# A change to a kernel

A Trainium2 kernel in raw Bass. Each change is traced through the code before it is run; then its result is given, and at the end why.

## The inputs

From the reference program:

~~~python
kernel_name = 'mk_macaron_d4_jaxref_r8_cdd0c4'
~~~

The reference program's inputs, by name, type and shape:

~~~text
L0_attn_x: float32 [16, 256, 128]
L0_attn_wq: float32 [128, 128]
L0_attn_bq: float32 [128]
L0_attn_wk: float32 [128, 128]
L0_attn_bk: float32 [128]
L0_attn_wv: float32 [128, 128]
L0_attn_bv: float32 [128]
L0_attn_wo: float32 [128, 128]
L0_attn_bo: float32 [128]
L0_ffn_router_w: float32 [128, 8]
L0_ffn_router_b: float32 [8]
L0_ffn_w1: float32 [8, 128, 1024]
L0_ffn_b1: float32 [8, 1024]
L0_ffn_w2: float32 [8, 512, 128]
L0_ffn_b2: float32 [8, 128]
L1_attn_Wq: float32 [128, 128]
L1_attn_Wk: float32 [128, 128]
L1_attn_Wv: float32 [128, 128]
L1_attn_Wo: float32 [128, 128]
L1_attn_bo: float32 [128]
L1_ffn_router_w: float32 [64, 128]
L1_ffn_w_gate: float32 [64, 128, 96]
L1_ffn_w_up: float32 [64, 128, 96]
L1_ffn_w_down: float32 [64, 96, 128]
L1_ffn_ws_gate_up: float32 [128, 192]
L1_ffn_ws_down: float32 [96, 128]
L2_attn_W_Q: float32 [128, 1024]
L2_attn_W_K: float32 [128, 1024]
L2_attn_W_V: float32 [128, 1024]
L2_attn_W_fc: float32 [1024, 128]
L2_attn_gamma: float32 [128]
L2_attn_beta: float32 [128]
L2_ffn_Wr: float32 [48, 128]
L2_ffn_W1: float32 [48, 4, 128, 128]
L2_ffn_b1: float32 [48, 4, 128]
L2_ffn_W2: float32 [48, 4, 128, 32]
L2_ffn_b2: float32 [48, 4, 32]
L3_attn_W_q: float32 [128, 128]
L3_attn_W_k: float32 [128, 128]
L3_attn_W_v: float32 [128, 128]
L3_attn_W_o: float32 [128, 128]
L3_ffn_w1_w: float32 [512, 128]
L3_ffn_w1_s: float32 [512]
L3_ffn_w2_w: float32 [512, 128]
L3_ffn_w2_s: float32 [512]
L3_ffn_h1_w: float32 [512, 512]
L3_ffn_h1_s: float32 [512]
L3_ffn_h2_w: float32 [512, 512]
L3_ffn_h2_s: float32 [512]
L3_ffn_w3_w: float32 [128, 512]
L3_ffn_w3_s: float32 [128]
~~~

## The kernel

This version passes the check below. Parts that the changes do not touch are left out, as marked.

~~~python
from contextlib import ExitStack, contextmanager
import concourse.bass as bass
from concourse import mybir
F32 = mybir.dt.float32
BF16 = mybir.dt.bfloat16
U32 = mybir.dt.uint32
ALU = mybir.AluOpType
ACT = mybir.ActivationFunctionType
AX = mybir.AxisListType
P = 128
D = 128
B, N = 16, 256
TOKENS = B * N
TILES = TOKENS // P
CT = 4
CW = CT * P
CHUNKS = TILES // CT
class Signal:
    def __init__(self, sem, ahead):
        self.sem = sem
        self.ahead = ahead
    def past(self, n):
        return n + 1 + self.ahead
# ... lines 24 to 32 left out
    def sig(self, name, ahead=0):
        s = Signal(self.ctx.enter_context(self.nc.semaphore(self.prefix + name)), ahead)
        self.made.append(s)
        return s
# ... lines 37 to 42 left out
    def sb(self, name, shape, dt=F32):
        return self.ctx.enter_context(self.nc.sbuf_tensor(self.prefix + name, shape, dt))
# ... lines 45 to 60 left out
def rows(t, first, count=1):
    return t[:, bass.ds(first, count), :]
class Core:
    def __init__(self, nc, ctx, inputs, out):
# ... lines 65 to 67 left out
        def sb(name, shape, dt=F32):
            return ctx.enter_context(nc.sbuf_tensor(name, shape, dt))
# ... lines 70 to 73 left out
        self.rstd = self.fields[:, :, D + 6]
        self.nmr = self.fields[:, :, D + 7]
        self.ident = sb("ident", [P, P])
        self.mean = sb("mean", [P, TILES])
# ... lines 78 to 91 left out
def ln_signals(s, tp_banks=2):
    s.tp_banks = tp_banks
    s.xn_ready = s.sig("xn_ready")
    s.tp_ready = s.sig("tp_ready", 2)
    s.xnt_ready = s.sig("xnt_ready", 2)
    s.scale_ready = s.sig("scale_ready")
    s.var_ready = s.sig("var_ready")
    s.tp = s.ps("tp", [P, tp_banks, CW])
def ln_scales_dve(dve, core, s, ln_eps=1e-5):
# ... lines 101 to 103 left out
    dve.tensor_tensor(t1, me, mo, ALU.subtract)
    dve.tensor_tensor(t2, core.sums[:, :, 2], core.sums[:, :, 5], ALU.add)
    dve.drain()
    dve.tensor_scalar(core.mean[:, :], t0, 0.5, None, ALU.mult)
# ... lines 108 to 112 left out
def ln_scale_pool(pool, core, s, c):
    tiles = bass.ds(c * CT, CT)
    pool.tensor_tensor(core.rstd[:, tiles], core.ln_t[:, 2, tiles], core.power[:, 0:CT],
                       ALU.pow).then_inc(s.scale_ready.sem, 1)
def ln_scales_pool(pool, core, s, chunks=range(CHUNKS)):
    if 0 in chunks:
        pool.wait_ge(s.var_ready.sem, s.var_ready.past(0))
    for c in chunks:
        ln_scale_pool(pool, core, s, c)
def ln_dve(dve, core, s, c, u, copied=None):
    dve.wait_ge(s.scale_ready.sem, s.scale_ready.past(c))
# ... lines 124 to 126 left out
    for j in range(CT):
        t = c * CT + j
        last = dve.tensor_scalar(core.xn[:, u, j, :], core.x[:, bass.ds(t, 1), :],
                                 core.mean[:, bass.ds(t, 1)], core.rstd[:, bass.ds(t, 1)],
                                 ALU.subtract, ALU.mult)
    last.then_inc(s.xn_ready.sem, 1)
def ln_pe(pe, core, s, c, u):
    pe.wait_ge(s.xn_ready.sem, s.xn_ready.past(c))
    pe.wait_ge(s.xnt_ready.sem, s.xnt_ready.past(c - s.tp_banks))
    for j in range(CT):
        last = pe.transpose(s.tp[:, u % s.tp_banks, j * P:(j + 1) * P], core.xn[:, u, j, :], core.ident[:, :])
# ... lines 138 to 141 left out
def new_sums_dve(dve, core, c, tiles=range(CT)):
    for j in tiles:
        t = c * CT + j
        last = dve.bn_stats(core.sums[:, bass.ds(t, 1), :], core.x[:, bass.ds(t, 1), :])
    return last
def each_pair(eng, first, last, body):
    assert first % 2 == 0 and last % 2 == 0
    with eng.Fori(first // 2, last // 2) as pair:
# ... lines 150 to 159 left out
GROUPS = 4
HW = DH + 1
class L0Weights:
    def __init__(self, core, s):
        w = core.w
        self.EXPERTS, _, self.WIDE = w["L0_ffn_w1"].shape
# ... lines 166 to 180 left out
        self.after = s.sb("after", [P, TILES], BF16)
        self.first = s.sb("first", [P, self.SLOTS])
        self.spare = s.sb("spare", [P, self.SLOTS])
        self.zero = s.sb("zero", [P, self.EXPERTS, TILES])
def l0_ffn(core, held, load):
    nc, w = core.nc, core.w
    EXPERTS, WIDE, HID, HB, SLOTS = held.EXPERTS, held.WIDE, held.HID, held.HB, held.SLOTS
# ... lines 188 to 191 left out
    with stage(nc) as s:
# ... lines 193 to 247 left out
        nmr_ready = s.sig("nmr_ready")
# ... lines 249 to 289 left out
        def _(sp):
# ... lines 291 to 298 left out
            sp.wait_ge(nmr_ready.sem, nmr_ready.past(0))
# ... lines 300 to 312 left out
        def _(pool):
            ln_scales_pool(pool, core, s, range(2))
# ... lines 315 to 326 left out
            ln_scales_pool(pool, core, s, range(2, CHUNKS))
# ... lines 328 to 348 left out
        def _(dve):
# ... lines 350 to 352 left out
            if load:
# ... lines 354 to 358 left out
                dve.tensor_scalar(held.first[:, :], count_i[:, 0:SLOTS], float(P), None, ALU.mult)
                dve.drain()
                dve.tensor_scalar(held.spare[:, :], held.first[:, :], held.part[:, 0:1], float(TOKENS + 1), ALU.add, ALU.add)
                dve.wait_ge(router_loaded.sem, 32)
            def shift():
                dve.wait_ge(s.scale_ready.sem, s.scale_ready.past(CHUNKS - 1))
                dve.scalar_tensor_tensor(core.nmr[:, :], core.mean[:, :], -1.0, core.rstd[:, :],
                                         ALU.mult, ALU.mult).then_inc(nmr_ready.sem, 1)
            def cut_b2():
# ... lines 368 to 370 left out
                dve.tensor_tensor(b2_rest[:, :], b2_rows[:, :], b2_cut[:, 0, :], ALU.subtract)
# ... lines 372 to 374 left out
                dve.tensor_tensor(b2_cut[:, 2, :], b2_rest[:, :], b2_cut[:, 1, :], ALU.subtract).then_inc(b2_cut_done.sem, 1)
            for c in range(CHUNKS):
                if c + 2 < CHUNKS:
                    ln_dve(dve, core, s, c + 2, c % 2)
                if c == 2:
                    shift()
# ... lines 381 to 383 left out
                dve.tensor_tensor(rows(logits, c * CT, CT), yp[:, 0, 0:CT * EXPERTS].rearrange("p (t e) -> p t e", e=EXPERTS),
# ... lines 385 to 408 left out
            dve.tensor_tensor(padded[:, :], run[:, :, TILES - 1], start[:, :], ALU.subtract)
# ... lines 410 to 418 left out
            dve.tensor_tensor(padded[:, :], pad_end[:, :], padded[:, :], ALU.subtract)
            dve.drain()
            dve.tensor_tensor(padded[:, :], padded[:, :], start[:, :], ALU.subtract)
            dve.tensor_tensor(run[:, :, :], run[:, :, :], tot[:, :, :], ALU.subtract)
# ... lines 423 to 456 left out
            dve.tensor_tensor(later[:, :, :], held.first[:, :].unsqueeze(2).to_broadcast([P, SLOTS, EXPERTS]),
# ... lines 458 to 470 left out
            def gate(i, u):
# ... lines 472 to 474 left out
                for f in range(HB):
                    cols = slice(f * P, (f + 1) * P)
# ... lines 477 to 498 left out
        def _(act):
            for c in range(CHUNKS):
                ln_act(act, core, s, c, c % 2)
            def fill_xs(i, u, half, more):
# ... lines 503 to 505 left out
                act.activation(xs[:, u, :], xg[:, one, 0:D], ACT.Identity,
                               bias=xg[:, one, D + 7:D + 8], scale=xg[:, one, D + 6:D + 7]).then_inc(xs_ready.sem, 1)
# ... lines 508 to 514 left out
            def gate(i, u):
# ... lines 516 to 518 left out
                for f in range(HB):
                    cols = slice(f * P, (f + 1) * P)
# ... lines 521 to 527 left out
            act.activation(slot_id[:, :, 0, :], slot_hot[:, :, :], ACT.Copy, scale=held.part[:, 0:1]).then_inc(part_ids.sem, 1)
# ... lines 529 to 630 left out
def l0_attn(core):
# ... lines 632 to 637 left out
    with stage(nc) as s:
        s.scale_ready = s.sig("scale_ready")
# ... lines 640 to 658 left out
        first = s.ps("first", [P, CW])
        back = s.ps("back", [P, 2, NT, P])
        cum = s.ps("cum", [P, 2, BANKS, CW])
        pq, tpl = first[:, 0:3 * P], first[:, 3 * P:4 * P]
# ... lines 663 to 668 left out
        nmr_ready = s.sig("nmr_ready")
        xn_ready = s.sig("xn_ready")
# ... lines 671 to 731 left out
        def _(dve):
            def shift(c):
                tiles = slice(c * CT, (c + 1) * CT)
                dve.wait_ge(s.scale_ready.sem, s.scale_ready.past(c))
                dve.scalar_tensor_tensor(nmr[:, tiles], core.mean[:, tiles], -1.0, core.rstd[:, tiles],
                                         ALU.mult, ALU.mult).then_inc(nmr_ready.sem, 1)
            def cut_bias():
# ... lines 739 to 742 left out
                dve.tensor_tensor(flat(bias_rest), flat(bias_row), bias_cut[:, 0, :], ALU.subtract)
# ... lines 744 to 746 left out
                dve.tensor_tensor(bias_cut[:, 2, :], flat(bias_rest), bias_cut[:, 1, :], ALU.subtract).then_inc(bias_cut_done.sem, 1)
# ... lines 748 to 775 left out
            def add(b):
                xs = rows(core.x, b * NT, NT)
# ... lines 778 to 783 left out
            shift(0)
            shift(1)
# ... lines 786 to 788 left out
            for t in range(TILES):
                if t % CT == 2 and t // CT + 2 < CHUNKS:
                    shift(t // CT + 2)
# ... lines 792 to 803 left out
        def _(act):
            def normal(t):
                if t % CT == 0:
                    act.wait_ge(nmr_ready.sem, nmr_ready.past(t // CT))
                if t >= 4:
                    act.wait_ge(turned.sem, turned.past(t - 4))
                act.activation(xn(t), core.x[:, t, :], ACT.Identity, bias=nmr[:, t:t + 1],
                               scale=core.rstd[:, t:t + 1]).then_inc(xn_ready.sem, 1)
# ... lines 812 to 826 left out
            for t in range(4):
                normal(t)
# ... lines 829 to 832 left out
            for t in range(TILES):
                if t + 4 < TILES:
                    normal(t + 4)
# ... lines 836 to 843 left out
        def _(pe):
            def turn_x(t):
                pe.wait_ge(xn_ready.sem, xn_ready.past(t))
# ... lines 847 to 897 left out
                if t % NT == 1 and t > NT:
                    turn_o(t // NT - 1)
                if t % NT == 0 and t > NT:
                    out_product(t // NT - 2)
            out_product(B - 2)
            turn_o(B - 1)
            out_product(B - 1)
def l1_ffn(core):
    nc, w = core.nc, core.w
    EXPERTS, _, F = w["L1_ffn_w_gate"].shape
    CAP = 64
# ... lines 909 to 914 stand in the diff
    GROUPS_OF = HALF * P // GROUP
    PER_TILE = P // GROUP
    LOW = -3.0e38
    TW = D + EXPERTS + 4
    I32 = mybir.dt.int32
    with stage(nc) as s:
        s.scale_ready = s.sig("scale_ready")
        s.var_ready = s.sig("var_ready")
        wr_raw = s.sb("wr_raw", [EXPERTS, D])
        wr = s.sb("wr", [P, EXPERTS])
        wsgu = s.sb("wsgu", [P, 2 * F])
# ... lines 926 to 936 left out
        bits_f = s.sb("bits_f", [P, GROUP])
        within = s.sb("within", [P, GROUP])
        weighing = s.sb("weighing", [P, P])
        grouping = s.sb("grouping", [P, PER_TILE], BF16)
        table_rows = s.sb("table_rows", [P, TILES, TW])
        xnt = s.sb("xnt_all", [P, CHUNKS, CW])
        top = s.sb("top", [P, TILES, TOP])
        top_exp = s.sb("top_exp", [P, TILES, TOP])
        rest = s.sb("rest", [P, CT, EXPERTS])
        mask = s.sb("mask", [P, HALF, 2, EXPERTS], BF16)
        wsum = s.sb("wsum", [P, TILES])
# ... lines 948 to 954 stand in the diff
        found_i = s.sb("found_i", [P, CAP], I32)
        group_i = s.sb("group_i", [P, CAP], I32)
        bit_i = s.sb("bit_i", [P, CAP, GROUP], I32)
        both = s.sb("both", [EXPERTS, 2 * CAP])
        firsts = s.sb("firsts", [EXPERTS, 3 * CAP])
        token_i = s.sb("token_i", [P, PAIRS], I32)
        lane_i = s.sb("lane_i", [P, PAIRS], I32)
        tile_i = s.sb("tile_i", [P, PAIRS], I32)
        row = s.sb("row", [P, PAIRS])
        empty = s.sb("empty", [P, PAIRS])
        from_i = s.sb("from_i", [P, PAIRS], U32)
# ... lines 966 to 974 left out
        acc = [core.x, core.all_xn, table_rows[:, :, 0:D], xnt[:, :, :].rearrange("p c (t d) -> p (c t) d", d=D)]
        tp = s.ps("tp", [P, 2, CW])
        gu = s.ps("gu", [P, 2, CW])
        ly = s.ps("ly", [P, 2, CW])
# ... lines 979 to 983 left out
        zeroed = s.sig("zeroed")
        wr_turned = s.sig("wr_turned")
        wr_kept = s.sig("wr_kept")
        nmr_ready = s.sig("nmr_ready")
        xn_ready = s.sig("xn_ready")
# ... lines 989 to 991 left out
        shifted = s.sig("shifted")
        chosen = s.sig("chosen")
        exp_done = s.sig("exp_done")
        top_shifted = s.sig("top_shifted")
        top_exp_done = s.sig("top_exp_done")
        sums_inverted = s.sig("sums_inverted")
        grouped = s.sig("grouped")
        found_ready = s.sig("found_ready")
        moved = s.sig("moved")
        firsts_ready = s.sig("firsts_ready")
        listed = s.sig("listed")
        index_ready = s.sig("index_ready")
        shared_up = s.sig("shared_up")
        silu_done = s.sig("silu_done")
        up_kept = s.sig("up_kept")
# ... lines 1007 to 1013 stand in the diff
        xt_done = s.sig("xt_done")
        xt_kept = s.sig("xt_kept", 1)
        gu_done = s.sig("gu_done")
        gated = s.sig("gated", 2)
        h_done = s.sig("h_done", 2)
        y_done = s.sig("y_done")
        y_kept = s.sig("y_kept", 2)
        acc_loaded = [s.sig(f"acc_loaded{q}") for q in range(4)]
        s.ready()
        ROWS = TOKENS + CAP
        table, sums = core.table_dram, core.acc_dram
        block = s.ctx.enter_context(nc.Block())
        def logits(c, j):
            return ly[:, c % 2, j * EXPERTS:(j + 1) * EXPERTS]
        def region_rows(b):
            return sums[b * ROWS:b * ROWS + TOKENS, :].rearrange("(p t) d -> p t d", p=P)
        @block.sync
        def _(sp):
            for t, m in ((wr_raw, "router_w"), (wsgu, "ws_gate_up"), (wsd, "ws_down")):
                sp.dma_start(t[:, :], w[f"L1_ffn_{m}"]).then_inc(w_loaded.sem, 16)
            def load(n, q):
                for t, m in ((wg, "w_gate"), (wu, "w_up"), (wd, "w_down")):
                    sp.dma_start(t[:, q, :, :], w[f"L1_ffn_{m}"].rearrange("(b n) i o -> n i b o", b=2)[bass.ds(n, 1)].rearrange("n i b o -> i (n b) o")).then_inc(ring_loaded[q].sem, 16)
# ... lines 1037 to 1055 stand in the diff
                    load(ring * RING + q + RING, q)
            for u in range(2):
                sp.wait_ge(added[u].sem, 16 * PAIRS // 2)
            for q in range(4):
                tiles = slice(q * 8, (q + 1) * 8)
                for b in range(4):
                    sp.dma_start(acc[b][:, tiles, :], region_rows(b)[:, tiles, :]).then_inc(acc_loaded[q].sem, 16)
        @block.gpsimd
        def _(pool):
            ln_scales_pool(pool, core, s, range(2))
            pool.iota(part_i[:, :], pattern=[[0, 1]], base=0, channel_multiplier=1).then_inc(counts_filled.sem, 1)
            pool.iota(base_i[:, :], pattern=[[-4 * GROUP, GROUPS_OF]], base=4 * GROUP * (TOKENS // GROUP - 1), channel_multiplier=0).then_inc(counts_filled.sem, 1)
            for j in range(GROUP):
# ... lines 1069 to 1078 stand in the diff
                pool.wait_ge(up_kept.sem, up_kept.past(c))
# ... lines 1080 to 1097 stand in the diff
                pool.indirect_dma_start(xg[:, n % RING, :], None, table,
                                        bass.IndirectOffsetOnAxis(ap=from_i[:, n:n + 1], axis=0)).then_inc(xg_loaded[n % RING].sem, 16)
            for n in range(RING):
                gather(n)
            for n in range(PAIRS):
                pool.wait_ge(y_kept.sem, y_kept.past(n))
                if n + RING < PAIRS and n > 0:
                    gather(n + RING)
                if n > 1:
                    pool.wait_ge(added[n % 2].sem, 16 * (n // 2))
                pool.indirect_dma_start(sums, bass.IndirectOffsetOnAxis(ap=to_i[:, n:n + 1], axis=0),
                                        yo[:, n % RING, :], None, compute_op=ALU.add).then_inc(added[n % 2].sem, 16)
                if n == 0:
                    gather(RING)
            for q in range(RING):
                pool.wait_ge(xg_loaded[q].sem, 16 * (PAIRS // RING))
            for u in range(2):
                pool.wait_ge(added[u].sem, 16 * PAIRS // 2)
# ... lines 1116 to 1121 stand in the diff
                dve.scalar_tensor_tensor(core.nmr[:, tiles], core.mean[:, tiles], -1.0, core.rstd[:, tiles],
                                         ALU.mult, ALU.mult).then_inc(nmr_ready.sem, 1)
            def constants():
                dve.wait_ge(counts_filled.sem, 2 + 3 * GROUP)
                dve.tensor_copy(part[:, :], part_i[:, :])
                dve.tensor_copy(base[:, :], base_i[:, :])
                dve.tensor_tensor(weighing[:, :].rearrange("p (g j) -> p g j", j=GROUP),
                                  core.ident[:, :].rearrange("p (g j) -> p g j", j=GROUP),
                                  bits_f[:, :].unsqueeze(1).to_broadcast([P, PER_TILE, GROUP]), ALU.mult)
                dve.drain()
                dve.tensor_scalar(upper[:, :], part[:, :], float(CAP), None, ALU.is_ge)
# ... lines 1133 to 1141 left out
            def choose(c):
                tiles = slice(c * CT, (c + 1) * CT)
# ... lines 1144 to 1148 left out
                    dve.match_replace(rest[:, j, :], top[:, c * CT + j, :], logits(c, j), LOW)
                lg = ly[:, c % 2, 0:CT * EXPERTS].rearrange("p (t e) -> p t e", e=EXPERTS)
                dve.tensor_tensor(table_rows[:, tiles, D:D + EXPERTS], lg, top[:, tiles, 0:1].to_broadcast([P, CT, EXPERTS]),
                                  ALU.subtract).then_inc(shifted.sem, 1)
                dve.drain()
                first = c * CT % HALF
                dve.tensor_tensor(mask[:, first:first + CT, c * CT // HALF, :], rest[:, :, :], lg, ALU.not_equal).then_inc(chosen.sem, 1)
            def largest(out, data, n):
                dve.max(out, data)
                dve.drain()
                if n < ROUNDS - 1:
# ... lines 1160 to 1172 stand in the diff
            dve.drain()
            dve.tensor_tensor(key[:, :], key[:, :], kt[:, 0, :], ALU.add)
            dve.drain()
            for r in range(ROUNDS):
                if r == 1:
                    dve.wait_ge(top_exp_done.sem, 1)
                    dve.tensor_reduce(wsum[:, :], top_exp[:, :, :], AX.X, ALU.add)
                    dve.drain()
                    dve.reciprocal(wsum[:, :], wsum[:, :])
                    dve.drain()
                    dve.tensor_scalar(table_rows[:, :, D + EXPERTS], wsum[:, :], 0.5, None, ALU.mult).then_inc(sums_inverted.sem, 1)
# ... lines 1184 to 1198 left out
            dve.tensor_scalar(found[:, :], found[:, :], later_half[:, 0:1], 0.0, ALU.subtract, ALU.max).then_inc(found_ready.sem, 1)
# ... lines 1200 to 1224 left out
            def keep(n, q, ring):
# ... lines 1226 to 1231 left out
                for b in range(2):
                    lanes = slice(b * CAP, (b + 1) * CAP)
                    last = dve.tensor_scalar(yo[lanes, q, :], ly[lanes, q % 2, 0:P], xg[lanes, q, bass.ds(e + b * PAIRS, 1)],
# ... lines 1235 to 1246 left out
            for q in range(4):
                dve.wait_ge(acc_loaded[q].sem, 64)
                c8 = slice(q * 8, (q + 1) * 8)
                dve.tensor_tensor(core.x[:, c8, :], core.x[:, c8, :], acc[1][:, c8, :], ALU.add)
                dve.tensor_tensor(acc[2][:, c8, :], acc[2][:, c8, :], acc[3][:, c8, :], ALU.add)
                dve.drain()
                dve.tensor_tensor(core.x[:, c8, :], core.x[:, c8, :], acc[2][:, c8, :], ALU.add)
                dve.drain()
                for c in (2 * q, 2 * q + 1):
                    new_sums_dve(dve, core, c)
        @block.scalar
        def _(act):
# ... lines 1259 to 1265 stand in the diff
                                          scale=core.rstd[:, t:t + 1])
                last.then_inc(xn_ready.sem, 1)
# ... lines 1268 to 1286 stand in the diff
                a = tp if c % 2 else gu
                act.wait_ge(shared_up.sem, shared_up.past(c))
                if c >= 2:
                    act.wait_ge(shared_h.sem, shared_h.past(c - 2))
                act.activation(sg[:, c % 2, :], a[0:F, 0, :], ACT.Silu).then_inc(silu_done.sem, 1)
# ... lines 1292 to 1300 stand in the diff
                    keep_shared(c - 1)
            keep_shared(CHUNKS - 1)
            def turn(n, q):
                act.wait_ge(xt_done.sem, xt_done.past(n))
                act.activation(xgt[:, q % 2, :], tp[:, 0, 0:P], ACT.Copy).then_inc(xt_kept.sem, 1)
            def gate(n, q):
                u = q % 2
                act.wait_ge(gu_done.sem, gu_done.past(n))
                act.wait_ge(h_done.sem, h_done.past(n - 2))
                act.activation(gs[:, u, :], gu[0:F, u, 0:P], ACT.Silu).then_inc(gated.sem, 1)
            turn(0, 0)
# ... lines 1312 to 1320 left out
        def _(pe):
            pe.wait_ge(w_loaded.sem, 48)
            pe.transpose(kt[:, 0, 0:EXPERTS], wr_raw[:, :], core.ident[0:EXPERTS, 0:EXPERTS]).then_inc(wr_turned.sem, 1)
            def turn_x(c):
                pe.wait_ge(xn_ready.sem, xn_ready.past(c))
                if c >= 2:
                    pe.wait_ge(xnt_ready.sem, xnt_ready.past(c - 2))
                for j in range(CT):
                    last = pe.transpose(tp[:, c % 2, j * P:(j + 1) * P], table_rows[:, c * CT + j, 0:D], core.ident[:, :])
# ... lines 1330 to 1347 left out
            def shared_down(c):
                pe.wait_ge(shared_h.sem, shared_h.past(c))
                if c >= 2:
                    pe.wait_ge(shared_kept.sem, shared_kept.past(c - 2))
                for j in range(CT):
                    last = pe.matmul(ly[:, c % 2, j * P:(j + 1) * P], hsh[:, c % 2, j * P:(j + 1) * P], wsd[:, :], start=True, stop=True)
# ... lines 1354 to 1373 left out
            pe.wait_ge(shared_kept.sem, shared_kept.past(CHUNKS - 1))
# ... lines 1375 to 1388 left out
            def down(n, q):
# ... lines 1390 to 1392 left out
                for b in range(2):
                    last = pe.matmul(ly[:, u, 0:P], hp[:, u, b * P:(b + 1) * P], wd[:, q, b, :], start=b == 0, stop=b == 1)
# ... lines 1395 to 1408 left out
def l1_attn(core):
# ... lines 1410 to 1412 left out
    with stage(nc) as s:
# ... lines 1414 to 1432 left out
        exp_done = s.sig("exp_done", 2)
# ... lines 1434 to 1451 left out
        def _(pool):
            ln_scales_pool(pool, core, s)
        @block.vector
        def _(dve):
# ... lines 1456 to 1463 left out
            def invert(c, u):
                dve.wait_ge(exp_done.sem, exp_done.past(2 * c + 1))
# ... lines 1466 to 1475 left out
            def body(c, u, ahead=2):
# ... lines 1477 to 1488 left out
                xs = rows(core.x, c * CT, CT)
# ... lines 1490 to 1502 left out
        def _(act):
            def exps(c, u):
# ... lines 1505 to 1509 left out
                last.then_inc(exp_done.sem, 1)
# ... lines 1511 to 1514 left out
                last.then_inc(exp_done.sem, 1)
# ... lines 1516 to 1532 left out
        def _(pe):
            def project(c, u):
                pe.wait_ge(s.xnt_ready.sem, s.xnt_ready.past(c))
                pe.wait_ge(exp_done.sem, exp_done.past(2 * c - 2))
                pe.matmul(kp[:, :, :].rearrange("p t n -> p (t n)"), wm["Wk"][:, :], core.xnt[:, u, :],
                          start=True, stop=True).then_inc(projected.sem, 1)
                pe.wait_ge(exp_done.sem, exp_done.past(2 * c - 1))
# ... lines 1540 to 1553 left out
            def body(c, u, ahead=2):
                pe.wait_ge(exp_done.sem, exp_done.past(2 * c))
# ... lines 1556 to 1558 left out
                pe.wait_ge(exp_done.sem, exp_done.past(2 * c + 1))
# ... lines 1560 to 1588 left out
def l2_ffn(core, held=None):
    nc, w = core.nc, core.w
    EXPERTS, S, _, _ = w["L2_ffn_W1"].shape
    K = D // S
# ... lines 1593 to 1599 left out
    GROUPS = ((0, LANES), (LANES, EXPERTS - LANES))
# ... lines 1601 to 1605 left out
    with stage(nc) as s:
        s.scale_ready = s.sig("scale_ready")
# ... lines 1608 to 1628 left out
        before = s.sb("before", [P, CAP // 2])
# ... lines 1630 to 1665 left out
        zeroed = s.sig("zeroed")
# ... lines 1667 to 1669 left out
        xn_ready = s.sig("xn_ready")
# ... lines 1671 to 1679 left out
        exp_done = s.sig("exp_done")
# ... lines 1681 to 1699 left out
        def region_rows(b):
            return sums[b * ROWS:(b + 1) * ROWS, :].rearrange("(p t) d -> p t d", p=P)
# ... lines 1702 to 1704 left out
        def _(sp):
# ... lines 1706 to 1713 left out
            for n in range(TILES // 8):
                tiles = slice(n * 8, (n + 1) * 8)
                sp.dma_start(region_rows(1)[:, tiles, :], zero[:, :, :]).then_inc(zeroed.sem, 16)
            sp.dma_start(region_rows(0), core.x[:, :, :]).then_inc(zeroed.sem, 16)
# ... lines 1718 to 1720 left out
            sp.wait_ge(xn_ready.sem, xn_ready.past(CHUNKS - 1))
# ... lines 1722 to 1726 left out
            if held:
                for (m, ob, _, _), loaded in zip(held.mats, raw_loaded):
                    sp.dma_start(raw[m][:, :, :], w[f"L3_ffn_{m}_w"].rearrange("(a p) i -> p a i", p=P)).then_inc(loaded.sem, 16)
                    with nc.allow_non_contiguous_dma("one scale a row"):
# ... lines 1731 to 1749 left out
            for q in range(4):
                tiles = slice(q * 8, (q + 1) * 8)
                sp.dma_start(core.x[:, tiles, :], region_rows(0)[:, tiles, :]).then_inc(acc_loaded[q].sem, 16)
                sp.dma_start(acc_b[:, tiles, :], region_rows(1)[:, tiles, :]).then_inc(acc_loaded[q].sem, 16)
        @block.gpsimd
        def _(pool):
            ln_scales_pool(pool, core, s, range(2))
# ... lines 1757 to 1761 left out
            ln_scales_pool(pool, core, s, range(2, CHUNKS))
            pool.wait_ge(rows_stored.sem, 16)
            pool.wait_ge(zeroed.sem, 16 * (TILES // 8 + 1))
# ... lines 1765 to 1788 left out
        def _(dve):
            def normal(c):
                dve.wait_ge(s.scale_ready.sem, s.scale_ready.past(c))
                for t in range(c * CT, (c + 1) * CT):
                    last = dve.tensor_scalar(core.all_xn[:, t, :], core.x[:, t, :], core.mean[:, t:t + 1], core.rstd[:, t:t + 1],
                                             ALU.subtract, ALU.mult)
                last.then_inc(xn_ready.sem, 1)
            def cut_b2():
# ... lines 1797 to 1799 left out
                dve.tensor_tensor(b2_rest[:, :], b2_raw[:, :], b2_cut[:, 0, :], ALU.subtract)
# ... lines 1801 to 1803 left out
                dve.tensor_tensor(b2_cut[:, 2, :], b2_rest[:, :], b2_cut[:, 1, :], ALU.subtract).then_inc(b2_cut_done.sem, 1)
# ... lines 1805 to 1821 left out
            def pick(out, va, pa, vb, pb, n):
                lanes = slice(0, n)
                dve.tensor_tensor(above[lanes, :], va, vb, ALU.is_ge)
                dve.tensor_tensor(step[lanes, :], pa, pb, ALU.subtract)
# ... lines 1826 to 1835 left out
            def sort_step(j):
# ... lines 1837 to 1847 left out
                dve.tensor_tensor(wide(step), pa, pb, ALU.subtract)
# ... lines 1849 to 1858 left out
                last = dve.tensor_tensor(half(b, 1, 1), pa, wide(step), ALU.subtract)
# ... lines 1860 to 1876 left out
            def weigh(g):
                dve.wait_ge(exp_done.sem, exp_done.past(g))
# ... lines 1879 to 1881 left out
            def place(g):
                dve.wait_ge(slots_turned.sem, slots_turned.past(g))
                first, count = GROUPS[g]
                here = slice(first, first + count)
                dve.tensor_copy(from_i[:, here], slots(g)[:, 1, 0:count])
                dve.tensor_copy(to_i[:, first:first + count:2], slots(g)[:, 1, 0:count:2])
                dve.tensor_copy(prob_s[:, here], slots(g)[:, 0, 0:count])
                dve.tensor_scalar(to_i[:, first + 1:first + count:2], slots(g)[:, 1, 1:count:2], float(ROWS), None,
                                  ALU.add).then_inc(index_ready.sem, 1)
            ln_scales_dve(dve, core, s)
            normal(0)
            normal(1)
# ... lines 1894 to 1897 left out
            for c in range(2, CHUNKS):
                normal(c)
# ... lines 1900 to 1922 left out
            for q in range(4):
                dve.wait_ge(acc_loaded[q].sem, 32)
                c8 = slice(q * 8, (q + 1) * 8)
# ... lines 1926 to 1930 left out
        def _(act):
# ... lines 1932 to 1943 left out
            if held:
                for (m, ob, _, _), loaded in zip(held.mats, raw_loaded):
                    act.wait_ge(loaded.sem, 32)
                    for o in range(ob):
                        last = act.activation(raw[m][:, o, :], raw[m][:, o, :], ACT.Copy, scale=scl[m][:, o:o + 1])
                    last.then_inc(raw_scaled.sem, 1)
                n = 0
                for m, ob, width, half in held.mats:
                    for o in range(ob if width > P else 1):
                        act.wait_ge(raw_turned.sem, raw_turned.past(n))
                        to = held.wt[m][:, 0, :].rearrange("p (q i) -> p q i", q=4) if width == P else held.wt[m][:, :, o * P:(o + 1) * P]
                        act.activation(to, hu[:, n % 2, :].rearrange("p (q i) -> p q i", q=4), ACT.Copy, scale=half).then_inc(wt_kept.sem, 1)
                        n += 1
            def exp(g):
                act.wait_ge(merged.sem, merged.past(g))
                act.activation(final[:, 0, :], final[:, 0, :], ACT.Exp, bias=big[:, 0:1], accum_out=esum[:, 0:1]).then_inc(exp_done.sem, 1)
# ... lines 1960 to 1972 left out
            def keep(n):
# ... lines 1974 to 1979 left out
                act.activation(yo[:, n % RING, :].rearrange("p (j c) -> p j c", j=S),
                               lp[:, u, :].rearrange("p (j c) -> p j c", j=S)[:, :, 0:K], ACT.Copy,
                               scale=prob_s[:, n:n + 1]).then_inc(y_kept.sem, 1)
            exp(0)
            turn(0)
            for n in range(EXPERTS):
# ... lines 1986 to 1990 left out
                if n == SECOND - 1:
                    exp(1)
            keep(EXPERTS - 1)
        @block.tensor
        def _(pe):
# ... lines 1996 to 2000 left out
            def turn_x(c):
                pe.wait_ge(xn_ready.sem, xn_ready.past(c))
# ... lines 2003 to 2007 left out
            def route(g, c):
                lanes = slice(c // 2 * LANES, (c // 2 + 1) * LANES)
# ... lines 2010 to 2056 left out
            def down(n):
# ... lines 2058 to 2061 left out
                for j in range(S):
                    first = (n * S + j) * K
                    pe.matmul(lp[:, u, j * P:(j + 1) * P], h[:, u, j, :], w2_flat[:, first:first + P], start=j == 0, stop=False)
# ... lines 2065 to 2077 left out
def l2_attn(core):
# ... lines 2079 to 2083 left out
    GROUP = PAIRS // 2
# ... lines 2085 to 2088 left out
    with stage(nc) as s:
# ... lines 2090 to 2161 left out
        def _(pool):
            ln_scales_pool(pool, core, s)
# ... lines 2164 to 2171 left out
        def _(dve):
            def normal(c, u, full):
                dve.wait_ge(s.scale_ready.sem, s.scale_ready.past(c))
                dve.wait_ge(s.tp_ready.sem, s.tp_ready.past(c - 2))
                if full:
                    dve.wait_ge(kx_done.sem, kx_done.past(4 * c - 5))
                for j in range(CT):
                    t = c * CT + j
                    last = dve.tensor_scalar(xa[:, u, j, 0:D], core.x[:, bass.ds(t, 1), :].rearrange("p a d -> p (a d)"),
                                             core.mean[:, bass.ds(t, 1)], core.rstd[:, bass.ds(t, 1)],
                                             ALU.subtract, ALU.mult)
                last.then_inc(s.xn_ready.sem, 1)
# ... lines 2184 to 2188 left out
            def divide(b, u, i):
                dve.wait_ge(share_loaded.sem, b * 32 + 32)
                for h in range(2):
                    here = slice(h * GROUP, (h + 1) * GROUP)
                    dve.tensor_tensor(qn[:, i, here, :], qt[:, u, here, i * N:(i + 1) * N], share[:, here, :],
                                      ALU.mult).then_inc(qn_ready.sem, 1)
            def add(n, i):
                for t in range(NT):
                    j = n * NT + t
                    dve.tensor_scalar(r[:, i, t, :], core.x[:, bass.ds(j, 1), :], core.mean[:, bass.ds(j, 1)],
                                      core.rstd[:, bass.ds(j, 1)], ALU.subtract, ALU.mult)
# ... lines 2200 to 2211 left out
                for t in range(NT):
                    dve.tensor_scalar(r[:, i, t, :], r[:, i, t, :], rm[:, t, 0:1], rd[:, t:t + 1], ALU.subtract, ALU.mult)
# ... lines 2214 to 2217 left out
                xs = rows(core.x, n * NT, NT)
# ... lines 2219 to 2223 left out
            normal(0, 0, False)
            dve.wait_ge(vectors_loaded.sem, 32)
            def body(c, u, before, after):
                for i in range(2):
                    b = 2 * c + i
                    invert(b)
                    if i == 0 and after:
                        normal(c + 1, 1 - u, before)
# ... lines 2232 to 2238 left out
        def _(act):
# ... lines 2240 to 2250 left out
            def keep_kx(b):
                for part, (first, banks, count) in enumerate(((0, slice(0, 2), 3), (FIRST, slice(2, 3), 2))):
                    act.wait_ge(kx_done.sem, kx_done.past(2 * b + part))
                    pairs = slice(first, first + 3 * 2 if part == 0 else PAIRS)
# ... lines 2255 to 2257 left out
                    for a in range(2):
                        rows_a = slice(a * HV, (a + 1) * HV)
# ... lines 2260 to 2298 left out
        def _(pe):
            def turn_x(c, u):
                pe.wait_ge(s.xn_ready.sem, s.xn_ready.past(c))
# ... lines 2302 to 2347 left out
            def m_products(b, h):
                pe.wait_ge(kxt_ready.sem, kxt_ready.past(2 * b + h))
                for n in range(GROUP):
                    for a in range(2):
                        rows_a = slice(a * HV, (a + 1) * HV)
# ... lines 2353 to 2375 left out
            for n in range(4):
                h, a = n // 2, n % 2
                rows_a = slice(a * HV, (a + 1) * HV)
# ... lines 2379 to 2436 left out
def l3_ffn(core, held, first, ahead=None):
# ... lines 2438 to 2440 left out
    HALF = HB // 2
# ... lines 2442 to 2444 left out
    EARLY = 2
    SCALE = 1.0 / DH ** 0.5
    with stage(nc) as s:
# ... lines 2448 to 2467 left out
        if first:
# ... lines 2469 to 2499 left out
        if not first:
# ... lines 2501 to 2507 left out
        if first:
# ... lines 2509 to 2532 left out
        if not first:
            @block.sync
            def _(sp):
                out_rows = core.out.rearrange("b (n p) d -> p (b n) d", p=P)
                for c in range(CHUNKS):
                    tiles = slice(c * CT, (c + 1) * CT)
                    sp.wait_ge(x_added.sem, x_added.past(c))
                    sp.dma_start(out_rows[:, tiles, :], core.x[:, tiles, :]).then_inc(out_stored.sem, 16)
                sp.wait_ge(out_stored.sem, 16 * CHUNKS)
        @block.gpsimd
        def _(pool):
            ln_scales_pool(pool, core, s)
            if first:
                pool.wait_ge(a_var_ready.sem, 1)
                for c in range(EARLY):
                    tiles = slice(c * CT, (c + 1) * CT)
                    pool.tensor_tensor(core.rstd[:, tiles], core.ln_t[:, 2, tiles], core.power[:, 0:CT],
                                       ALU.pow).then_inc(a_scale_ready.sem, 1)
        @block.vector
        def _(dve):
            ln_scales_dve(dve, core, s)
            ln_dve(dve, core, s, 0, 0)
            if first:
                for m in LAYERS:
# ... lines 2557 to 2559 left out
                    dve.tensor_tensor(s3, a11, a21, ALU.subtract)
                    dve.drain()
                    dve.tensor_tensor(s2, s1, a11, ALU.subtract)
                    dve.drain()
                    dve.tensor_tensor(s4, a12, s2, ALU.subtract).then_inc(mixed.sem, 1)
            def early_scales():
                tiles = slice(0, EARLY * CT)
                me, mo = core.sums[:, tiles, 1], core.sums[:, tiles, 4]
                t0, t1, t2 = (core.ln_t[:, i, tiles] for i in range(3))
                dve.tensor_tensor(t0, me, mo, ALU.add)
                dve.tensor_tensor(t1, me, mo, ALU.subtract)
                dve.tensor_tensor(t2, core.sums[:, tiles, 2], core.sums[:, tiles, 5], ALU.add)
                dve.drain()
                dve.tensor_scalar(core.mean[:, tiles], t0, 0.5, None, ALU.mult)
# ... lines 2574 to 2577 left out
            def early_normal(a, tiles=range(CT)):
# ... lines 2579 to 2581 left out
                for j in tiles:
                    t = a * CT + j
                    last = dve.tensor_scalar(xa[:, j, :], core.x[:, t, :], core.mean[:, t:t + 1], core.rstd[:, t:t + 1],
                                             ALU.subtract, ALU.mult)
                if CT - 1 in tiles:
                    last.then_inc(a_xn_ready.sem, 1)
            def early_left(a, n):
                dve.wait_ge(a_first_cut.sem, a_first_cut.past(2 * a + n))
                dve.scalar_tensor_tensor(left[n], s.tp[:, 0, :], SCALE if n else 1.0, parts[:, n, 0, :],
                                         ALU.mult, ALU.subtract).then_inc(a_left_ready.sem, 1)
            def early_last(a, n):
                dve.wait_ge(a_second_cut.sem, a_second_cut.past(2 * a + n))
                dve.tensor_tensor(parts[:, n, 2, :], left[n], parts[:, n, 1, :], ALU.subtract).then_inc(a_split_done.sem, 1)
            def early(c, k, at):
                if not first or not isinstance(c, int):
# ... lines 2597 to 2616 left out
            def layer(c, k, src):
# ... lines 2618 to 2627 left out
                dve.tensor_tensor(t2[:, :, :], wsum[:, :, :], b12, ALU.subtract).then_inc(t_ready.sem, 1)
                dve.tensor_tensor(t3[:, :, :], b22, b12, ALU.subtract).then_inc(t_ready.sem, 1)
                dve.tensor_tensor(t1[:, :, :], b12, b11, ALU.subtract).then_inc(t_ready.sem, 1)
                dve.drain()
                dve.tensor_tensor(t4[:, :, :], b21, t2[:, :, :], ALU.subtract).then_inc(t_ready.sem, 1)
# ... lines 2633 to 2655 left out
            def body(c, u, more=True):
                if more:
                    ln_dve(dve, core, s, c + 1, 1 - u)
                elif first:
# ... lines 2660 to 2668 left out
                xs = rows(core.x, c * CT, CT)
                dve.tensor_tensor(xs, xs, y[:, u, :, :], ALU.add).then_inc(x_added.sem, 1)
                if first:
# ... lines 2672 to 2677 left out
        def _(act):
# ... lines 2679 to 2682 left out
            def early_cut(a, n):
# ... lines 2684 to 2686 left out
                act.activation(parts[:, n, 0, :], s.tp[:, 0, :], ACT.Copy, scale=SCALE if n else 1.0).then_inc(a_first_cut.sem, 1)
# ... lines 2688 to 2690 left out
            def early(c, k, at):
                if not first or not isinstance(c, int):
# ... lines 2693 to 2711 left out
            def body(c, u, more=True):
# ... lines 2713 to 2717 left out
                elif first:
# ... lines 2719 to 2731 left out
        def _(pe):
# ... lines 2733 to 2748 left out
            def early(c, k, at):
                if not first or not isinstance(c, int):
# ... lines 2751 to 2771 left out
            def layer(c, k, src):
# ... lines 2773 to 2791 left out
                if first:
# ... lines 2793 to 2806 left out
            def body(c, u, more=True):
# ... lines 2808 to 2819 left out
                elif first:
# ... lines 2821 to 2836 left out
def l3_attn(core, ahead):
# ... lines 2838 to 2847 left out
    HALF = HEADS // 2
# ... lines 2849 to 2852 left out
    EARLY = 2
    T_FIRST = 2
    with stage(nc) as s:
# ... lines 2856 to 2904 left out
        exp_done = s.sig("exp_done", 2)
# ... lines 2906 to 2964 left out
        def _(pool):
            ln_scales_pool(pool, core, s, range(2))
# ... lines 2967 to 2971 left out
            ln_scales_pool(pool, core, s, range(2, CHUNKS))
            def split(c, u):
                nothing = zero[:, :].to_broadcast([P, CW])
                for n in range(2):
# ... lines 2976 to 2980 left out
                    pool.tensor_tensor(left[:, n, :], proj[:, n, :], parts[:, n, 0, :], ALU.subtract).then_inc(split_step.sem, 1)
# ... lines 2982 to 2984 left out
                    pool.tensor_tensor(parts[:, n, 2, :], left[:, n, :], parts[:, n, 1, :], ALU.subtract).then_inc(split_done.sem, 1)
            each_pair(pool, 2, CHUNKS, split)
        @block.vector
        def _(dve):
# ... lines 2989 to 2997 left out
            def split_maxima(i):
# ... lines 2999 to 3002 left out
                dve.scalar_tensor_tensor(rest[:, i, :, :], m, -1.0, m3[:, i, :, 0, :], ALU.mult, ALU.subtract)
# ... lines 3004 to 3006 left out
                dve.tensor_tensor(m3[:, i, :, 2, :], rest[:, i, :, :], m3[:, i, :, 1, :], ALU.subtract).then_inc(m3_ready.sem, 1)
# ... lines 3008 to 3013 left out
            def add(b):
                xs = rows(core.x, b * NT, NT)
# ... lines 3016 to 3059 left out
        def _(act):
            def keep(c, n):
# ... lines 3062 to 3064 left out
                act.activation(proj[:, n, :], pj[:, :], ACT.Copy, scale=1.0 / DH ** 0.5 if n else 1.0).then_inc(pj_kept.sem, 1)
            def exp(b, n):
                act.wait_ge(sc_done.sem, sc_done.past(STEPS * b + n))
                act.wait_ge(av_done.sem, av_done.past(BURSTS * b + (n - RING) // 2))
                act.activation(e[:, n % RING, :, :], sc[:, n % 2, :, :], ACT.Exp).then_inc(exp_done.sem, 1)
# ... lines 3070 to 3089 left out
            def body(c, u, before, after):
                for i in range(2):
                    b = 2 * c + i
                    prev, more = i or before, i == 0 or after
                    for n in range(STEPS):
                        exp(b, n)
# ... lines 3096 to 3114 left out
        def _(pe):
# ... lines 3116 to 3139 left out
            def key_scores(b, slot, n):
                h, k = n // 4 * QUAD + n % 2 * 2, n // 2 % 2
                pe.wait_ge(exp_done.sem, exp_done.past(STEPS * b + n - 2))
# ... lines 3143 to 3146 left out
            def values(b, u, i, m):
                quad, k = m // 2, m % 2
                half, cols = quad // 2, slice(quad % 2 * N, (quad % 2 + 1) * N)
                if quad % 2 == 0 and k == 0:
                    pe.wait_ge(ob_kept.sem, ob_kept.past(2 * b + half - 2))
                pe.wait_ge(exp_done.sem, exp_done.past(STEPS * b + 2 * m + 1))
# ... lines 3153 to 3265 left out
def begin(core):
    nc = core.nc
    with stage(nc) as s:
        PIECES = 4
# ... lines 3270 to 3274 left out
        def _(sp):
            x_rows = core.w["L0_attn_x"].rearrange("b (n p) d -> p (b n) d", p=P)
            for n in range(PIECES):
                tiles = slice(n * TILES // PIECES, (n + 1) * TILES // PIECES)
                sp.dma_start(core.x[:, tiles, :], x_rows[:, tiles, :]).then_inc(x_loaded[n].sem, 16)
# ... lines 3280 to 3295 left out
        core = Core(nc, ctx, inputs, out)
# ... lines 3297 to 3328 left out
~~~

## The check

Each version is built for the chip and then run in the instruction-level simulator with its race detector on. The run must end, and the outputs must be finite and agree with the reference within bounds. A version can fail by a data race, a semaphore race, a deadlock, NaN or inf, wrong values, a read of memory that it has not written, or a refusal by the build. The simulator fills memory that was never written with NaN and refuses most reads of bytes that still belong to an earlier tile.

## Change 1, to the kernel above

~~~diff
--- before.py
+++ after.py
@@ -909,6 +909,7 @@
     PAIRS = EXPERTS // 2
     TOP = 8
     RING = 4
+    SHARED = 3
     HALF = TILES // 2
     ROUNDS = CAP // TOP
     GROUP = 4
@@ -948,7 +949,7 @@
         sg = s.sb("sg", [F, 2, CW])
         su = s.sb("su", [F, 2, CW])
         hsh = s.sb("hsh", [F, 2, CW])
-        ysc = s.sb("ysc", [P, 2, CW])
+        ysc = s.sb("ysc", [P, SHARED, CW])
         key = s.sb("key", [P, GROUPS_OF])
         key2 = s.sb("key2", [P, CAP, GROUP])
         found = s.sb("found", [P, CAP])
@@ -1007,7 +1008,7 @@
         shared_h = s.sig("shared_h")
         shared_y = s.sig("shared_y")
         shared_kept = s.sig("shared_kept")
-        shared_added = s.sig("shared_added")
+        shared_stored = s.sig("shared_stored")
         rows_stored = s.sig("rows_stored")
         ring_loaded = [s.sig(f"ring_loaded{q}") for q in range(RING)]
         added, xg_loaded = s.pool_dmas(core)[0:2], s.pool_dmas(core)[2:2 + RING]
@@ -1037,19 +1038,20 @@
             for q in range(RING):
                 load(q, q)
             sp.wait_ge(zero_filled.sem, 2)
-            for b in range(1, 4):
+            sp.dma_start(region_rows(0), core.x[:, :, :]).then_inc(zeroed.sem, 16)
+            for b in range(2, 4):
                 for n in range(TILES // 8):
                     sp.dma_start(region_rows(b)[:, n * 8:(n + 1) * 8, :], zero[:, :, :]).then_inc(zeroed.sem, 16)
             for b in range(4):
                 sp.dma_start(sums[b * ROWS + TOKENS:(b + 1) * ROWS, :], zero[0:CAP, 0, :]).then_inc(zeroed.sem, 16)
             sp.dma_start(table[TOKENS:ROWS, :], zero[0:CAP, 0:2, :].rearrange("p a d -> p (a d)")[:, 0:TW]).then_inc(zeroed.sem, 16)
-            sp.wait_ge(exp_done.sem, exp_done.past(CHUNKS - 1))
+            sp.wait_ge(exp_done.sem, exp_done.past(1))
             sp.wait_ge(sums_inverted.sem, 1)
             sp.dma_start(table[0:TOKENS, :].rearrange("(p t) d -> p t d", p=P), table_rows[:, :, :]).then_inc(rows_stored.sem, 16)
-            for q in range(4):
-                tiles = slice(q * 8, (q + 1) * 8)
-                sp.wait_ge(shared_added.sem, shared_added.past(2 * q + 1))
-                sp.dma_start(region_rows(0)[:, tiles, :], core.x[:, tiles, :]).then_inc(zeroed.sem, 16)
+            for c in range(CHUNKS):
+                sp.wait_ge(shared_kept.sem, shared_kept.past(c))
+                sp.dma_start(region_rows(1)[:, c * CT:(c + 1) * CT, :],
+                             ysc[:, c % SHARED, :].rearrange("p (t d) -> p t d", d=D)).then_inc(shared_stored.sem, 16)
             with sp.Fori(0, PAIRS // RING - 1) as ring:
                 for q in range(RING):
                     sp.wait_ge(y_done.sem, y_done.past(ring * RING + q))
@@ -1069,10 +1071,9 @@
                 pool.memset(bits[:, j:j + 1], 1 << (GROUP - 1 - j)).then_inc(counts_filled.sem, 1)
                 pool.memset(bits_f[:, j:j + 1], float(1 << (GROUP - 1 - j))).then_inc(counts_filled.sem, 1)
                 pool.memset(within[:, j:j + 1], float(GROUP - j)).then_inc(counts_filled.sem, 1)
-            ln_scales_pool(pool, core, s, range(2, 4))
+            ln_scales_pool(pool, core, s, range(2, CHUNKS))
             pool.memset(table_rows[:, :, D + EXPERTS + 1:TW], 0.0).then_inc(zero_filled.sem, 1)
             pool.memset(zero[:, :, :], 0.0).then_inc(zero_filled.sem, 1)
-            ln_scales_pool(pool, core, s, range(4, CHUNKS))
             pool.memset(hp[:, :, :], 0.0).then_inc(hp_clear.sem, 1)
             def gate_shared(c):
                 pool.wait_ge(silu_done.sem, silu_done.past(c))
@@ -1080,18 +1081,12 @@
                 if c >= 2:
                     pool.wait_ge(shared_y.sem, shared_y.past(c - 2))
                 pool.tensor_tensor(hsh[:, c % 2, :], sg[:, c % 2, :], su[:, c % 2, :], ALU.mult).then_inc(shared_h.sem, 1)
-            def add_shared(c):
-                pool.wait_ge(shared_kept.sem, shared_kept.past(c))
-                xc = rows(core.x, c * CT, CT)
-                pool.tensor_tensor(xc, xc, ysc[:, c % 2, :].rearrange("p (a b) -> p a b", a=CT), ALU.add).then_inc(shared_added.sem, 1)
             for c in range(CHUNKS):
                 gate_shared(c)
-                if c:
-                    add_shared(c - 1)
-            add_shared(CHUNKS - 1)
             pool.wait_ge(index_ready.sem, 1)
             pool.wait_ge(rows_stored.sem, 16)
-            pool.wait_ge(zeroed.sem, 16 * (3 * TILES // 8 + 5 + 4))
+            pool.wait_ge(zeroed.sem, 16 * (2 * TILES // 8 + 5 + 1))
+            pool.wait_ge(shared_stored.sem, 16 * CHUNKS)
             def gather(n):
                 if n >= RING:
                     pool.wait_ge(y_kept.sem, y_kept.past(n - RING))
@@ -1116,6 +1111,12 @@
             s.reset_pool_dmas(pool)
         @block.vector
         def _(dve):
+            def normal(c):
+                dve.wait_ge(s.scale_ready.sem, s.scale_ready.past(c))
+                for t in range(c * CT, (c + 1) * CT):
+                    last = dve.tensor_scalar(table_rows[:, t, 0:D], core.x[:, t, :], core.mean[:, t:t + 1], core.rstd[:, t:t + 1],
+                                             ALU.subtract, ALU.mult)
+                last.then_inc(xn_ready.sem, 1)
             def shift(c):
                 tiles = slice(c * CT, (c + 1) * CT)
                 dve.wait_ge(s.scale_ready.sem, s.scale_ready.past(c))
@@ -1160,13 +1161,16 @@
                     dve.match_replace(data, out, data, 0.0)
                     dve.drain()
             ln_scales_dve(dve, core, s)
-            shift(0)
-            shift(1)
+            normal(0)
+            normal(1)
             constants()
+            shift(2)
+            shift(3)
             for c in range(CHUNKS):
-                if c + 2 < CHUNKS:
-                    shift(c + 2)
                 choose(c)
+                if c < 2:
+                    shift(2 * c + 4)
+                    shift(2 * c + 5)
             dve.tensor_tensor(top_exp[:, :, :], top[:, :, :], top[:, :, 0:1].to_broadcast([P, TILES, TOP]), ALU.subtract).then_inc(top_shifted.sem, 1)
             dve.wait_ge(grouped.sem, 1)
             dve.scalar_tensor_tensor(key[:, :], kt[:, 0, :], 0.0, base[:, :], ALU.is_gt, ALU.mult)
@@ -1259,7 +1263,7 @@
             act.wait_ge(wr_turned.sem, 1)
             act.activation(wr[:, :], kt[:, 0, 0:EXPERTS], ACT.Copy).then_inc(wr_kept.sem, 1)
             def normal(c):
-                act.wait_ge(nmr_ready.sem, nmr_ready.past(c))
+                act.wait_ge(nmr_ready.sem, nmr_ready.past(c - 2))
                 for j in range(CT):
                     t = c * CT + j
                     last = act.activation(table_rows[:, t, 0:D], core.x[:, t, :], ACT.Identity, bias=core.nmr[:, t:t + 1],
@@ -1268,19 +1272,16 @@
             def keep_xnt(c):
                 act.wait_ge(tp_ready.sem, tp_ready.past(c))
                 act.activation(xnt[:, c, :], tp[:, c % 2, :], ACT.Copy).then_inc(xnt_ready.sem, 1)
-            def exp(c):
-                act.wait_ge(shifted.sem, shifted.past(c))
-                here = table_rows[:, c * CT:(c + 1) * CT, D:D + EXPERTS]
+            def exp(first, last):
+                act.wait_ge(shifted.sem, shifted.past(last))
+                here = table_rows[:, first * CT:(last + 1) * CT, D:D + EXPERTS]
                 act.activation(here, here, ACT.Exp).then_inc(exp_done.sem, 1)
-            normal(0)
-            normal(1)
             for c in range(CHUNKS):
                 keep_xnt(c)
                 if c + 2 < CHUNKS:
                     normal(c + 2)
-                if c:
-                    exp(c - 1)
-            exp(CHUNKS - 1)
+            exp(0, CHUNKS - 3)
+            exp(CHUNKS - 2, CHUNKS - 1)
             act.wait_ge(top_shifted.sem, 1)
             act.activation(top_exp[:, :, :], top_exp[:, :, :], ACT.Exp).then_inc(top_exp_done.sem, 1)
             def up_kept_of(c):
@@ -1292,9 +1293,9 @@
                 act.activation(su[:, c % 2, :], a[0:F, 1, :], ACT.Copy).then_inc(up_kept.sem, 1)
             def keep_shared(c):
                 act.wait_ge(shared_y.sem, shared_y.past(c))
-                if c >= 2:
-                    act.wait_ge(shared_added.sem, shared_added.past(c - 2))
-                act.activation(ysc[:, c % 2, :], ly[:, c % 2, :], ACT.Copy, scale=0.5).then_inc(shared_kept.sem, 1)
+                if c >= SHARED:
+                    act.wait_ge(shared_stored.sem, 16 * (c - SHARED + 1))
+                act.activation(ysc[:, c % SHARED, :], ly[:, c % 2, :], ACT.Copy, scale=0.5).then_inc(shared_kept.sem, 1)
             for c in range(CHUNKS):
                 up_kept_of(c)
                 if c:
~~~

### Trace

1. Hunks in order.
- `SHARED = 3`. `ysc` goes from `[P, 2, CW]` to `[P, SHARED, CW]`: 6144 bytes per partition, 2048 more than before.
- `shared_added` goes and `shared_stored` comes, a single semaphore.
- sync: `core.x` goes to region 0 up front. Only regions 2 and 3 are zeroed. The `exp_done` target becomes `past(1)`. Eight stores carry `ysc` slots to region 1.
- gpsimd: scales for 2..7 run in one call, `add_shared` is removed, and the `zeroed` and `shared_stored` waits change.
- vector: a new `normal(0)`, `normal(1)` writes `table_rows`. `shift` runs only for 2..7, in a new order.
- scalar: `normal` waits `past(c - 2)`, `exp` takes a range and is called twice, and `keep_shared` waits on `shared_stored`.

2. `ysc` size. F32 with CW = 512 gives 2 KiB per slot. The total cannot be formed from the printed lines, and the growth is 2 KiB.

3. `zeroed` count. The region 0 store gives 1 DMA, regions 2 and 3 give 2 * 4 = 8, the tails give 4 and the table tail 1, so 14 DMAs and 224. The pool waits `16 * (2 * TILES // 8 + 5 + 1)` = 16 * (8 + 6) = 224. Only the full total is waited for, so it cannot be met early. Region 1 rows 0..4095 are covered by eight stores of four tiles each. Its tail is covered by the `for b in range(4)` loop.

4. Does `core.x` change while the region 0 store reads it? The only printed changer in the middle of the stage was `add_shared`, now gone. The later reload of `acc[0]` on sync follows the two waits on `added`. Those adds are issued after the pool's `zeroed` wait of 224. The final sum is region 0 (x) plus region 1 (shared at scale 0.5) plus the expert adds, which keeps the values.

5. Can `xn_ready`, now raised by two engines, be met by the wrong one? DVE raises it to 1 and 2 in `normal(0)` and `normal(1)`. ACT's first raise is `normal(2)`, after `nmr_ready.past(0)` = 1, which comes from `shift(2)`. That instruction stands after both DVE normals and `constants()` in the strict FIFO DVE queue, whose printed `drain` lies between. The values 1, 2, 3 therefore come in one order.

6. `nmr_ready` trips. ACT `normal(2)` needs 1 (`shift(2)`), `normal(3)` needs 2, and `normal(4)` needs 3 (`shift(4)`, after `choose(0)`). `normal(7)` needs 6 (`shift(7)`, after `choose(1)`). `choose(0)` and `choose(1)` need logits of chunks 0 and 1, whose `keep_xnt` calls precede `normal(4)` on ACT. No cycle shows. The pool's scales 2..7 all come from one `var_ready` wait, so the DVE scale waits are served.

7. `exp`. `exp(0, 5)` waits `shifted` for 6 and `exp(6, 7)` for 8. `exp_done` reaches 2, and sync waits `past(1)` = 2. Both halves of the columns D..D+EXPERTS are then done before the table store. The DVE-written columns 0..D of chunks 0 and 1 are ordered through PE, `xnt_ready` and the logits. The zero columns are covered by `zero_filled` at 2.

8. `shared_stored` writers. Sync issues for each c: wait `shared_kept.past(c)` = c + 1, then a store of `ysc[:, c % SHARED, :]` with `.then_inc(shared_stored.sem, 16)`. No wait on `shared_stored` stands between two of the stores. Reader: ACT, for c >= 3, waits `16 * (c - SHARED + 1)` and then overwrites slot c % 3.

9. First binding trip, c = 3. ACT has completed `keep_shared` 0, 1 and 2 without any wait on a store. `shared_kept` is 3, so sync may have stores 0, 1 and 2 all in flight. ACT waits for 16 and then writes slot 0. Which increments can supply the 16? Each store runs on up to 16 SDMA engines, each adding 1 as its own share lands. The Trainium skill's DMA page, on why a DMA increments by 16, says that two DMAs in flight on one semaphore let early engine completions of the later one fill the count. The value 16 can be, for example, 12 from store 0 and 4 from store 1, with store 0 still reading slot 0.

10. Does the shared sync queue close it? The same page says completion is not FIFO per issuing engine and that nothing orders DMAs across the 16 engines. Being on one queue gives no closure.

11. Middle trip, c = 5: the wait is for 48 (stores 0, 1, 2) before slot 2 is overwritten. Stores 3 and 4 may be in flight, since `shared_kept` is 5, and can contribute. Last trip, c = 7: the wait is for 80 (stores 0..4) before slot 1. Stores 5 and 6 may be in flight. Every intermediate wait has the flaw. The pool's final wait of 128 is the full total and is sound.

12. Contrast with other DMA counts here. `ring_loaded`, `xg_loaded` and `added` are one per slot, `added[n % 2]` being waited for in full before its next DMA. `acc_loaded[q]` is waited for at its full 64. The new stream has one semaphore for three slots.

13. Is there a deadlock through sync? ACT `keep_shared(3)` now depends on a store behind `sums_inverted`, which DVE raises in round 1 after `grouped` and `top_exp_done`. ACT raises `top_exp_done` before the shared loop. Where PE raises `grouped` relative to `shared_down` is in left-out lines, so this stays undecided.

14. Weighing. Steps 3 to 7 close. The unordered slot overwrite of step 9 is the consequence of an ambiguous count, and the wait itself is met by different increments whenever two stores overlap. Nothing in the code prevents that overlap. The semaphore fault comes before the data race on `ysc` that follows from it. The deadlock of step 13 rests on unseen lines and ranks lower. The forecast is that the race detector rejects ACT's `shared_stored` wait, first at c = 3.

Verdict before the run: it fails with a semaphore race (chance of passing: 10 in 100).

### Result

The version failed with a semaphore race.

~~~text
SemaphoreRace: Activation (I-7875) waits for semaphore $244 s6_shared_stored >= 16, which can be met by SP (I-6889) (incremented it to 16) and also by SP (I-6893) (incremented it to 48): on hardware the wait may pass after either.
~~~

## Trying a fix

Step 9 found this fault. Activation's I-7875 is the wait for 16 before slot 0 is overwritten at `c` = 3; SP's I-6889 and I-6893 are the stores of `c` = 0 and `c` = 2, the first and third adders, at 16 and 48. Each store must follow its predecessor's full count.

~~~diff
--- before.py
+++ after.py
@@ -1051,4 +1051,6 @@
             for c in range(CHUNKS):
                 sp.wait_ge(shared_kept.sem, shared_kept.past(c))
+                if c:
+                    sp.wait_ge(shared_stored.sem, 16 * c)
                 sp.dma_start(region_rows(1)[:, c * CT:(c + 1) * CT, :],
                              ysc[:, c % SHARED, :].rearrange("p (t d) -> p t d", d=D)).then_inc(shared_stored.sem, 16)
~~~

Before store `c`, sync now waits for `16 * c`, so every later increment is ordered after those that Activation's wait for `16 * (c - SHARED + 1)` counts. Activation still needs only store `c - SHARED`, so no cycle is added. The three slots and the pool's final 128 stay, and no semaphore or SBUF is added. The remaining risk is a second fault that this race hid, such as the order question of step 13; a pass is likely. Chance of passing: 87 in 100.

The patched version passed the check.

The pass confirms that ordering the stores closes the race; the patched version was not run on a chip. It orders more than needed, giving up overlap between stores from different slots. "Each store must follow its predecessor's full count" is too strong: one semaphore per slot would order each count too. "Activation still needs only store `c - SHARED`" holds for the slot that it overwrites; its wait counts stores 0 to `c - SHARED`.

## Why change 1 failed

A wait for part of the total of a semaphore that DMAs raise is safe against an uncounted increment only when that increment is ordered after the wait or after the increments that the wait counted. The message states the ambiguity, and the Trainium skill's DMA page gives its ground: a DMA's 16 arrives as separate engine completions. Before the change ACT waited on `shared_added`, raised by 1 from one pool instruction per chunk. A chip could be harmed too: ACT could overwrite slot 0 while store 0 still reads it (not run).

The trace in hindsight. Steps 8 to 10 decided it. Step 11's values, 48 at `c = 5` and 80 at `c = 7`, recount correctly, as do the 224 of step 3 and the `nmr_ready` targets of step 6. Step 12 is false where it calls `added` one per slot: `added[n % 2]` gives two semaphores to the four slots `yo[:, n % RING, :]`; its counts are sound because each is waited for in full before the next DMA on that semaphore. Step 13 rested on left-out lines about `grouped`. The patched version keeps the stores behind `sums_inverted` and the first ACT wait at `c = 3`, and it ended, so no deadlock arises there. Steps 3 to 7 concern lines that also stand in the patched version and raised no error there.

To carry over. When DMA stores from a rotating buffer free its slots through a semaphore, check whether a second store can be issued on that semaphore before the first one's count is waited for; if so, an intermediate multiple of 16 does not name a store. Each increment that the wait does not count must be ordered after the wait or after the increments that it counts. One semaphore per slot, where the slot's next store is issued only after that wait, does this; so does a wait, before each store, for the full count of the stores before it.
